# Macaron block: ternary-weight gated FFNs around grouped-query attention

A Trainium2 kernel in Tile, and a series of changes to it. Each change is traced through the code, then its result is given.

During the first FFN, `ternary_weights` loads each hidden block of weights into `w`, quantizes it through `wb`, `wq` and `wneg` on the scalar, vector and gpsimd engines, and stores PE-transposed copies in the constants `w_guT` and `w_pT`. For each batch the kernel runs an FFN, attention, and a second FFN, all updating the resident `x` tiles. Attention projects q, k and v, applies rope, and for each of eight key heads builds transposed `qT` and `kT` tiles whose extra row carries the negated row maximum against a one. Scores go through PSUM to an `Exp` on the scalar engine, `weigh` accumulates weighted values and row sums in `o`, and `divide` normalises the result back into `q`. Tile derives the waits on tiles from the tiles' readers and writers, and each tag reuses its own slots.

## The inputs

The reference program's inputs, by name, type and shape:

~~~text
L0_attn_x: float32 [4, 1024, 512]
L0_attn_Wq: float32 [512, 512]
L0_attn_bq: float32 [512]
L0_attn_Wk: float32 [128, 512]
L0_attn_bk: float32 [128]
L0_attn_Wv: float32 [128, 512]
L0_attn_bv: float32 [128]
L0_attn_Wo: float32 [512, 512]
L0_attn_bo: float32 [512]
L0_ffn_w_gate_up: float32 [4096, 512]
L0_ffn_w_proj: float32 [512, 2048]
~~~

## The kernel

This version passes the check below.

~~~python
from contextlib import ExitStack
import numpy as np
import concourse.bass as bass
import concourse.tile as tile
from concourse import mybir
from concourse._compat import with_exitstack
from concourse.masks import make_identity
F32 = mybir.dt.float32
BF16 = mybir.dt.bfloat16
AF = mybir.ActivationFunctionType
ALU = mybir.AluOpType
AX = mybir.AxisListType
PSUM = bass.MemoryType.PSUM
P = 128
D = 512
H = 2048
HQ, HKV, HD = 32, 8, 16
G = HQ // HKV
SLOT = 32
GROUP = 64
ROPE_BASE = 10000.0
LN_EPS = 1e-5
RMS_EPS = float(np.finfo(np.float32).eps)
DC = D // P
HC = H // P
@with_exitstack
def tile_macaron_block(
    ctx: ExitStack,
    tc: tile.TileContext,
    x: bass.AP,
    wq: bass.AP,
    bq: bass.AP,
    wk: bass.AP,
    bk: bass.AP,
    wv: bass.AP,
    bv: bass.AP,
    wo: bass.AP,
    bo: bass.AP,
    w_gate_up: bass.AP,
    w_proj: bass.AP,
    cos: bass.AP,
    sin: bass.AP,
    out: bass.AP,
):
    nc = tc.nc
    B, T, _ = x.shape
    NT = T // P
    NB = T // 512
    KV = HKV * HD
    const = ctx.enter_context(tc.tile_pool(name="const", bufs=1))
    xpool = ctx.enter_context(tc.tile_pool(name="xpool", bufs=NT))
    small = ctx.enter_context(tc.tile_pool(name="small", bufs=4))
    ident = const.tile([P, P], F32, name="ident")
    make_identity(nc, ident)
    ident16 = const.tile([P, P], BF16, name="ident16")
    nc.vector.tensor_copy(ident16, ident)
    ones = const.tile([P, 1], F32, name="ones")
    nc.gpsimd.memset(ones, 1.0)
    mhalf = const.tile([P, 4], F32, name="mhalf")
    nc.gpsimd.memset(mhalf, -0.5)
    b_qkv = const.tile([P, D + 2 * KV], F32, name="b_qkv")
    b_o = const.tile([P, D], F32, name="b_o")
    cos_sb = const.tile([P, NT, HD], F32, name="cos_sb")
    sin_sb = const.tile([P, NT, HD], F32, name="sin_sb")
    w_qkvT = const.tile([P, DC, D + 2 * KV], F32, name="w_qkvT")
    w_oT = const.tile([P, DC, D], F32, name="w_oT")
    w_guT = [const.tile([P, DC, 2, P], F32, name=f"w_guT{c}") for c in range(HC)]
    w_pT = [const.tile([P, D], F32, name=f"w_pT{c}") for c in range(HC)]
    xt = {}
    def load_x(b, i):
        t = xpool.tile([P, D], F32, tag="x", name=f"x_{b}_{i}")
        nc.sync.dma_start(t, x[b, i * P : (i + 1) * P, :])
        xt[b, i] = t
    def ternary_weights(hc, wp, ps):
        w = wp.tile([P, 12, P], F32, tag="w", name=f"w_{hc}")
        r = slice(hc * P, (hc + 1) * P)
        ru = slice(H + hc * P, H + (hc + 1) * P)
        nc.sync.dma_start(w[:, 0:4, :], w_gate_up[r, :].rearrange("p (c k) -> p c k", k=P))
        nc.sync.dma_start(w[:, 4:8, :], w_gate_up[ru, :].rearrange("p (c k) -> p c k", k=P))
        nc.sync.dma_start(w[:, 8:12, :], w_proj[:, r].rearrange("(c p) k -> p c k", p=P))
        ng = 12 * P // GROUP
        grouped = "p c (a k) -> p (c a) k"
        wb = wp.tile([P, 12, P], BF16, tag="wb", name=f"wb_{hc}")
        nc.scalar.copy(wb, w)
        wbg = wb.rearrange(grouped, k=GROUP)
        mean = small.tile([P, ng], F32, tag="wmean", name=f"wmean_{hc}")
        nc.vector.tensor_reduce(mean, wbg, AX.X, ALU.add, apply_absolute_value=True)
        scale = small.tile([P, ng], BF16, tag="wscale", name=f"wscale_{hc}")
        nc.vector.tensor_scalar(scale, mean, 1.0 / GROUP, 1e-8, ALU.mult, ALU.max)
        hi = small.tile([P, ng], F32, tag="whi", name=f"whi_{hc}")
        nc.vector.tensor_scalar(hi, scale, 257.0 / 512.0, None, ALU.mult)
        lo = small.tile([P, ng], F32, tag="wlo", name=f"wlo_{hc}")
        nc.vector.tensor_scalar(lo, scale, -257.0 / 512.0, None, ALU.mult)
        wide = [P, ng, GROUP]
        q = wp.tile([P, ng, GROUP], BF16, tag="wq", name=f"wq_{hc}")
        nc.vector.tensor_tensor(q, wbg, hi.unsqueeze(2).to_broadcast(wide), ALU.is_gt)
        neg = wp.tile([P, ng, GROUP], BF16, tag="wneg", name=f"wneg_{hc}", bufs=1)
        nc.vector.tensor_tensor(neg, wbg, lo.unsqueeze(2).to_broadcast(wide), ALU.is_lt)
        nc.gpsimd.tensor_tensor(q, q, neg, ALU.subtract)
        nc.gpsimd.tensor_tensor(q, q, scale.unsqueeze(2).to_broadcast(wide), ALU.mult)
        nc.gpsimd.tensor_tensor(q, q, wbg, ALU.subtract)
        nc.vector.tensor_tensor(q, q, wbg, ALU.add)
        qc = q.rearrange("p (c a) k -> p c (a k)", c=12)
        for part in range(3):
            pt = ps.tile([P, DC, P], BF16, tag="gu", name=f"pw_{hc}_{part}")
            for c in range(DC):
                nc.tensor.transpose(pt[:, c, :], qc[:, part * DC + c, :], ident16)
            if part < 2:
                nc.scalar.copy(w_guT[hc][:, :, part, :], pt)
            else:
                nc.vector.tensor_copy(w_pT[hc].rearrange("p (c k) -> p c k", k=P), pt)
    def attention_weights(wp, ps, tag):
        rows = [(wq, w_qkvT, 0, DC), (wk, w_qkvT, D, 1), (wv, w_qkvT, D + KV, 1), (wo, w_oT, 0, DC)]
        for n, (src, dst, at, tiles) in enumerate(rows):
            for r in range(tiles):
                w = wp.tile([P, D], F32, tag="wa", name=f"wa_{n}_{r}")
                nc.sync.dma_start(w, src[r * P : (r + 1) * P, :])
                pt = ps.tile([P, DC, P], F32, tag=tag, name=f"pwa_{n}_{r}")
                for c in range(DC):
                    nc.tensor.transpose(pt[:, c, :], w[:, c * P : (c + 1) * P], ident)
                nc.vector.tensor_copy(dst[:, :, at + r * P : at + (r + 1) * P], pt)
        for src, at, n in ((bq, 0, D), (bk, D, KV), (bv, D + KV, KV)):
            nc.sync.dma_start(b_qkv[:, at : at + n], src.partition_broadcast(P))
        nc.sync.dma_start(b_o, bo.partition_broadcast(P))
        nc.sync.dma_start(cos_sb, cos)
        nc.sync.dma_start(sin_sb, sin)
    def inverse_root(dst, src, n):
        nc.gpsimd.tensor_tensor(dst, src, mhalf[:, :n], ALU.pow)
    def normalized(tiles, label, wp, ps, tag, dsts):
        n = len(tiles)
        mv = small.tile([P, n, 2], F32, tag="mv", name=f"mv_{label}")
        for i, t in enumerate(tiles):
            st = small.tile([P, 6], F32, tag="st", name=f"st_{label}_{i}")
            nc.vector.bn_stats(st, t)
            nc.vector.bn_aggr(mv[:, i, :], st)
        var = small.tile([P, n], F32, tag="var", name=f"var_{label}")
        nc.vector.tensor_scalar(var, mv[:, :, 1], LN_EPS, None, ALU.add)
        rstd = small.tile([P, n], F32, tag="rstd", name=f"rstd_{label}")
        inverse_root(rstd, var, n)
        for i, t in enumerate(tiles):
            xn = wp.tile([P, D], F32, tag="xn", name=f"xn_{label}_{i}")
            nc.vector.tensor_scalar(
                xn, t, mv[:, i, 0:1], rstd[:, i : i + 1], ALU.subtract, ALU.mult
            )
            pt = ps.tile([P, DC, P], F32, tag=tag, name=f"pxn_{label}_{i}")
            for c in range(DC):
                nc.tensor.transpose(pt[:, c, :], xn[:, c * P : (c + 1) * P], ident)
            nc.scalar.copy(dsts[i], pt)
    def ffn(b, which, before=None):
        with tc.tile_pool(name=f"f{b}{which}", bufs=2) as wp, tc.tile_pool(
            name=f"fp{b}{which}", bufs=4, space=PSUM
        ) as ps:
            for tb in range(NB):
                label = f"{which}_{b}_{tb}"
                tiles = [xt[b, tb * 4 + i] for i in range(4)]
                xT = wp.tile([P, DC, 512], F32, tag="xT", name=f"xT_{label}")
                dsts = [xT[:, :, i * P : (i + 1) * P] for i in range(4)]
                normalized(tiles, label, wp, ps, "gu", dsts)
                po = [ps.tile([P, D], F32, tag="po", name=f"po_{label}_{i}") for i in range(4)]
                acc = wp.tile([P, 512], F32, tag="acc", name=f"acc_{label}")
                def project(hc, h):
                    for i in range(4):
                        nc.tensor.matmul(
                            po[i],
                            lhsT=h[:, i * P : (i + 1) * P],
                            rhs=w_pT[hc],
                            start=(hc == 0),
                            stop=(hc == HC - 1),
                        )
                last = None
                for hc in range(HC):
                    if before is not None and tb == 0:
                        before(hc, wp, ps)
                    gu = []
                    for part in range(2):
                        pg = ps.tile([P, 512], F32, tag="gu", name=f"gu_{label}_{hc}_{part}")
                        for c in range(DC):
                            nc.tensor.matmul(
                                pg,
                                lhsT=w_guT[hc][:, c, part, :],
                                rhs=xT[:, c, :],
                                start=(c == 0),
                                stop=(c == DC - 1),
                            )
                        gu.append(pg)
                    if last is not None:
                        project(*last)
                    sg = wp.tile([P, 512], F32, tag="sg", name=f"sg_{label}_{hc}")
                    nc.scalar.activation(sg, gu[0], AF.Silu)
                    h = wp.tile([P, 512], F32, tag="h", name=f"h_{label}_{hc}", bufs=3)
                    nc.vector.tensor_tensor(h, sg, gu[1], ALU.mult)
                    if hc == 0:
                        nc.gpsimd.tensor_tensor(acc, h, h, ALU.mult)
                    else:
                        sq = wp.tile([P, 512], F32, tag="sq", name=f"sq_{label}_{hc}")
                        nc.gpsimd.tensor_tensor(sq, h, h, ALU.mult)
                        nc.gpsimd.tensor_tensor(acc, acc, sq, ALU.add)
                    last = hc, h
                project(*last)
                pq = ps.tile([P, 4], F32, tag="gu", name=f"pq_{label}")
                for i in range(4):
                    nc.tensor.matmul(
                        pq[:, i : i + 1],
                        lhsT=acc[:, i * P : (i + 1) * P],
                        rhs=ones,
                        start=True,
                        stop=True,
                    )
                ms = small.tile([P, 4], F32, tag="ms", name=f"ms_{label}")
                nc.vector.tensor_scalar(ms, pq, 1.0 / H, RMS_EPS, ALU.mult, ALU.add)
                inv = small.tile([P, 4], F32, tag="inv", name=f"inv_{label}")
                inverse_root(inv, ms, 4)
                half = small.tile([P, 4], F32, tag="half", name=f"half_{label}")
                nc.vector.tensor_scalar(half, inv, 0.5, None, ALU.mult)
                for i, t in enumerate(tiles):
                    nc.vector.scalar_tensor_tensor(
                        t, po[i], half[:, i : i + 1], t, ALU.mult, ALU.add
                    )
                    if which == "z":
                        at = (tb * 4 + i) * P
                        nc.sync.dma_start(out[b, at : at + P, :], t)
                        if b + 1 < B:
                            load_x(b + 1, tb * 4 + i)
    def attention(b):
        with tc.tile_pool(name=f"a{b}", bufs=1) as keep:
            q = keep.tile([P, NT, D], F32, name=f"q_{b}")
            ks = keep.tile([P, NT, HKV, HD], F32, name=f"ks_{b}")
            vs = keep.tile([P, NT, HKV, SLOT], F32, name=f"vs_{b}")
            nc.gpsimd.memset(vs[:, :, :, HD:], 1.0)
            with tc.tile_pool(name=f"ai{b}", bufs=2) as wp, tc.tile_pool(
                name=f"aip{b}", bufs=2, space=PSUM
            ) as ps:
                for i in range(NT):
                    xT = wp.tile([P, DC, P], F32, tag="xT", name=f"axT_{b}_{i}")
                    normalized([xt[b, i]], f"a_{b}_{i}", wp, ps, "pt", [xT])
                    pq = ps.tile([P, D], F32, tag="pq", name=f"pq_{b}_{i}")
                    pkv = ps.tile([P, 2 * KV], F32, tag="pkv", name=f"pkv_{b}_{i}")
                    for pd, cols in ((pq, slice(0, D)), (pkv, slice(D, D + 2 * KV))):
                        for c in range(DC):
                            nc.tensor.matmul(
                                pd,
                                lhsT=xT[:, c, :],
                                rhs=w_qkvT[:, c, cols],
                                start=(c == 0),
                                stop=(c == DC - 1),
                            )
                    NH = HQ + HKV
                    qk = wp.tile([P, NH, HD], F32, tag="qk", name=f"qk_{b}_{i}")
                    qkf = qk.rearrange("p h d -> p (h d)")
                    nc.vector.tensor_tensor(qkf[:, :D], pq, b_qkv[:, :D], ALU.add)
                    nc.vector.tensor_tensor(
                        qkf[:, D:], pkv[:, :KV], b_qkv[:, D : D + KV], ALU.add
                    )
                    nc.vector.tensor_tensor(
                        vs[:, i, :, :HD],
                        pkv[:, KV:].rearrange("p (h d) -> p h d", d=HD),
                        b_qkv[:, D + KV :].rearrange("p (h d) -> p h d", d=HD),
                        ALU.add,
                    )
                    hh = HD // 2
                    c_all = cos_sb[:, i, :].unsqueeze(1).to_broadcast([P, NH, HD])
                    s_lo = sin_sb[:, i, :hh].unsqueeze(1).to_broadcast([P, NH, hh])
                    s_hi = sin_sb[:, i, hh:].unsqueeze(1).to_broadcast([P, NH, hh])
                    rot = wp.tile([P, NH, HD], F32, tag="rot", name=f"rot_{b}_{i}")
                    nc.gpsimd.tensor_tensor(rot[:, :, :hh], qk[:, :, hh:], s_lo, ALU.mult)
                    nc.gpsimd.tensor_tensor(rot[:, :, hh:], qk[:, :, :hh], s_hi, ALU.mult)
                    qc = wp.tile([P, NH, HD], F32, tag="qc", name=f"qc_{b}_{i}")
                    nc.vector.tensor_tensor(qc, qk, c_all, ALU.mult)
                    nc.vector.tensor_tensor(
                        q[:, i, :].rearrange("p (h d) -> p h d", d=HD),
                        qc[:, :HQ, :],
                        rot[:, :HQ, :],
                        ALU.add,
                    )
                    nc.gpsimd.tensor_tensor(
                        ks[:, i, :, :], qc[:, HQ:, :], rot[:, HQ:, :], ALU.add
                    )
            with tc.tile_pool(name=f"ac{b}", bufs=2) as wp, tc.tile_pool(
                name=f"acp{b}", bufs=3, space=PSUM
            ) as ps:
                heads(b, q, ks, vs, keep, wp, ps)
            with tc.tile_pool(name=f"ao{b}", bufs=2) as wp, tc.tile_pool(
                name=f"aop{b}", bufs=2, space=PSUM
            ) as ps:
                for i in range(NT):
                    pt = ps.tile([P, DC, P], F32, tag="pt", name=f"pat_{b}_{i}")
                    for c in range(DC):
                        nc.tensor.transpose(pt[:, c, :], q[:, i, c * P : (c + 1) * P], ident)
                    aT = wp.tile([P, DC, P], F32, tag="aT", name=f"aT_{b}_{i}")
                    nc.scalar.copy(aT, pt)
                    pa = ps.tile([P, D], F32, tag="pa", name=f"pa_{b}_{i}")
                    for c in range(DC):
                        nc.tensor.matmul(
                            pa,
                            lhsT=aT[:, c, :],
                            rhs=w_oT[:, c, :],
                            start=(c == 0),
                            stop=(c == DC - 1),
                        )
                    ao = wp.tile([P, D], F32, tag="ao", name=f"ao_{b}_{i}")
                    nc.vector.tensor_tensor(ao, pa, b_o, ALU.add)
                    nc.gpsimd.tensor_tensor(xt[b, i], xt[b, i], ao, ALU.add)
    def heads(b, q, ks, vs, keep, wp, ps):
        qs = wp.tile([P, NT, G, SLOT], F32, tag="qs", name=f"qs_{b}", bufs=1)
        nc.gpsimd.memset(qs[:, :, :, HD:], 0.0)
        kr = wp.tile([P, NT, G, SLOT], F32, tag="kr", name=f"kr_{b}", bufs=1)
        nc.gpsimd.memset(kr[:, :, :, HD:], 1.0)
        qT, kT, pm = {}, {}, {}
        def turn_queries(g, n):
            pt = ps.tile([P, NT, P], F32, tag="s", name=f"pqT_{b}_{g}_{n}")
            for i in range(NT):
                nc.tensor.transpose(
                    pt[:, i, :], qs[:, i, :, :].rearrange("p j s -> p (j s)"), ident
                )
            nc.scalar.copy(qT[g], pt.rearrange("p i t -> p (i t)"))
        def build(g):
            cols = slice(g * G * HD, (g + 1) * G * HD)
            nc.gpsimd.tensor_copy(
                qs[:, :, :, :HD], q[:, :, cols].rearrange("p i (j d) -> p i j d", d=HD)
            )
            qT[g] = wp.tile([P, T], F32, tag="qT", name=f"qT_{b}_{g}")
            kT[g] = wp.tile([P, T], F32, tag="kT", name=f"kT_{b}_{g}")
            pm[g] = wp.tile([P, NT, G, 2], F32, tag="pm", name=f"pm_{b}_{g}")
            turn_queries(g, 0)
            nc.gpsimd.tensor_copy(
                kr[:, :, :, :HD], ks[:, :, g : g + 1, :].to_broadcast([P, NT, G, HD])
            )
            pt = ps.tile([P, NT, P], F32, tag="s", name=f"pkT_{b}_{g}")
            for i in range(NT):
                nc.tensor.transpose(
                    pt[:, i, :], kr[:, i, :, :].rearrange("p j s -> p (j s)"), ident
                )
            nc.vector.tensor_copy(kT[g], pt.rearrange("p i t -> p (i t)"))
        def maxima(g, n):
            i, pair, kh = n // 4, n // 2 % 2, n % 2
            s = ps.tile([P, 2, 512], F32, tag="s", name=f"sm_{b}_{g}_{n}")
            for e in range(2):
                r = (2 * pair + e) * SLOT
                nc.tensor.matmul(
                    s[:, e, :],
                    lhsT=qT[g][r : r + HD, i * P : (i + 1) * P],
                    rhs=kT[g][r : r + HD, kh * 512 : (kh + 1) * 512],
                    start=True,
                    stop=True,
                )
            nc.vector.tensor_reduce(
                pm[g][:, i, 2 * pair : 2 * pair + 2, kh], s, AX.X, ALU.max
            )
        def subtract_maxima(g):
            nc.vector.tensor_reduce(qs[:, :, :, HD], pm[g], AX.X, ALU.max, negate=True)
            turn_queries(g, 1)
        NM = NT * 4
        build(0)
        for n in range(NM):
            maxima(0, n)
        subtract_maxima(0)
        o = None
        due = []
        def weigh(g, qh, kc, pair, e):
            nonlocal o
            if kc == 0 and pair == 0:
                o = ps.tile([P, 512], F32, tag="o", name=f"o_{b}_{g}_{qh}", bufs=1)
            for n in range(2):
                j = 2 * pair + n
                nc.tensor.matmul(
                    o[j * SLOT : (j + 1) * SLOT, :],
                    lhsT=vs[:, kc, g, :],
                    rhs=e[:, n, :],
                    start=(kc == 0),
                    stop=(kc == NT - 1),
                )
            if kc == NT - 1 and pair == 1:
                oT = wp.tile([P, 512], F32, tag="oT", name=f"oT_{b}_{g}_{qh}", bufs=1)
                nc.vector.tensor_copy(oT, o)
                due.append((g, qh, oT))
        def divide(g, qh, oT):
            pt = ps.tile([P, 4, G, SLOT], F32, tag="t", name=f"t_{b}_{g}_{qh}", bufs=1)
            for i in range(4):
                nc.tensor.transpose(
                    pt[:, i, :, :].rearrange("p j s -> p (j s)"),
                    oT[:, i * P : (i + 1) * P],
                    ident,
                )
            rec = small.tile([P, 4, G], F32, tag="rec", name=f"rec_{b}_{g}_{qh}")
            nc.vector.reciprocal(rec, pt[:, :, :, HD])
            cols = slice(g * G * HD, (g + 1) * G * HD)
            nc.vector.tensor_tensor(
                q[:, qh * 4 : (qh + 1) * 4, cols].rearrange("p i (j d) -> p i j d", d=HD),
                pt[:, :, :, :HD],
                rec.unsqueeze(3).to_broadcast([P, 4, G, HD]),
                ALU.mult,
            )
        for g in range(HKV):
            steps = [(qh, kc) for qh in range(NB) for kc in range(NT)]
            more = g + 1 < HKV
            done = 0
            if more:
                build(g + 1)
            for n, (qh, kc) in enumerate(steps):
                es = []
                for pair in range(2):
                    s = ps.tile([P, 2, 512], F32, tag="s", name=f"s_{b}_{g}_{n}_{pair}")
                    for e in range(2):
                        r = (2 * pair + e) * SLOT
                        nc.tensor.matmul(
                            s[:, e, :],
                            lhsT=kT[g][r : r + HD + 1, kc * P : (kc + 1) * P],
                            rhs=qT[g][r : r + HD + 1, qh * 512 : (qh + 1) * 512],
                            start=True,
                            stop=True,
                        )
                    w = wp.tile([P, 2, 512], F32, tag="e", name=f"e_{b}_{g}_{n}_{pair}", bufs=3)
                    nc.scalar.activation(w, s, AF.Exp, scale=1.0 / HD**0.5)
                    es.append(w)
                want = min(NM, -(-NM * (n + 1) // (len(steps) - 2))) if more else 0
                if done < want:
                    maxima(g + 1, done)
                    done += 1
                if due:
                    divide(*due.pop())
                for pair in range(2):
                    weigh(g, qh, kc, pair, es[pair])
                while done < want:
                    maxima(g + 1, done)
                    done += 1
                if more and n == len(steps) - 2:
                    subtract_maxima(g + 1)
        divide(*due.pop())
    for i in range(NT):
        load_x(0, i)
    with tc.tile_pool(name="wstage", bufs=2) as stage:
        ffn(0, "a", before=lambda hc, _, ps: ternary_weights(hc, stage, ps))
    with tc.tile_pool(name="wattn", bufs=3) as stage, tc.tile_pool(
        name="wattnp", bufs=2, space=PSUM
    ) as ps:
        attention_weights(stage, ps, "wat")
    for b in range(B):
        if b > 0:
            ffn(b, "a")
        attention(b)
        ffn(b, "z")
def rope_tables(t):
    f = np.float32
    inv = f(1.0) / f(ROPE_BASE) ** (np.arange(0, HD, 2, dtype=f) / f(HD))
    ang = np.arange(t, dtype=f)[:, None] * inv[None, :].astype(f)
    c, s = np.cos(ang), np.sin(ang)
    tables = np.concatenate([c, c], 1), np.concatenate([-s, s], 1)
    return [
        np.ascontiguousarray(a.astype(f).reshape(t // P, P, HD).transpose(1, 0, 2)) for a in tables
    ]
_INS = [
    "L0_attn_x",
    "L0_attn_Wq",
    "L0_attn_bq",
    "L0_attn_Wk",
    "L0_attn_bk",
    "L0_attn_Wv",
    "L0_attn_bv",
    "L0_attn_Wo",
    "L0_attn_bo",
    "L0_ffn_w_gate_up",
    "L0_ffn_w_proj",
]
def kernel(**inputs):
    import concourse.bacc as bacc
    from concourse.bass_utils import run_bass_kernel_spmd as run
    nc = bacc.Bacc("TRN2", target_bir_lowering=False, num_devices=1)
    arrays = {f"in_{n}_dram": np.ascontiguousarray(inputs[n]) for n in _INS}
    shape = arrays["in_L0_attn_x_dram"].shape
    arrays["cos_dram"], arrays["sin_dram"] = rope_tables(shape[1])
    args = [
        nc.dram_tensor(n, a.shape, mybir.dt.from_np(a.dtype), kind="ExternalInput").ap()
        for n, a in arrays.items()
    ]
    args.append(nc.dram_tensor("out_0_dram", shape, F32, kind="ExternalOutput").ap())
    with tile.TileContext(nc) as tc:
        tile_macaron_block(tc, *args)
    r = run(nc, [arrays], core_ids=[0])
    return r.results[0]["out_0_dram"]
~~~

## The check

Each version is built for the chip and then run in the instruction-level simulator with its race detector on. The run must end, and the outputs must be finite and agree with the reference within bounds. A version can fail by a data race (a PSUM bank conflict among them), a semaphore race, a deadlock, NaN or inf, wrong values, a read of memory that it has not written, or a refusal by the build. The simulator fills memory that was never written with NaN and refuses most reads of bytes that still belong to an earlier tile. Tile gives a tile its slot at its first write; tiles of one tag take their slots in the order in which the code first writes them, while other ready work may be reordered; a deadlock over slots is found when the kernel is built.

## Change 1, to the kernel above

~~~diff
--- before.py
+++ after.py
@@ -75,9 +75,9 @@
         w = wp.tile([P, 12, P], F32, tag="w", name=f"w_{hc}")
         r = slice(hc * P, (hc + 1) * P)
         ru = slice(H + hc * P, H + (hc + 1) * P)
-        nc.sync.dma_start(w[:, 0:4, :], w_gate_up[r, :].rearrange("p (c k) -> p c k", k=P))
-        nc.sync.dma_start(w[:, 4:8, :], w_gate_up[ru, :].rearrange("p (c k) -> p c k", k=P))
-        nc.sync.dma_start(w[:, 8:12, :], w_proj[:, r].rearrange("(c p) k -> p c k", p=P))
+        nc.scalar.dma_start(w[:, 0:4, :], w_gate_up[r, :].rearrange("p (c k) -> p c k", k=P))
+        nc.scalar.dma_start(w[:, 4:8, :], w_gate_up[ru, :].rearrange("p (c k) -> p c k", k=P))
+        nc.scalar.dma_start(w[:, 8:12, :], w_proj[:, r].rearrange("(c p) k -> p c k", p=P))
         ng = 12 * P // GROUP
         grouped = "p c (a k) -> p (c a) k"
         wb = wp.tile([P, 12, P], BF16, tag="wb", name=f"wb_{hc}")
@@ -114,16 +114,16 @@
         for n, (src, dst, at, tiles) in enumerate(rows):
             for r in range(tiles):
                 w = wp.tile([P, D], F32, tag="wa", name=f"wa_{n}_{r}")
-                nc.sync.dma_start(w, src[r * P : (r + 1) * P, :])
+                nc.scalar.dma_start(w, src[r * P : (r + 1) * P, :])
                 pt = ps.tile([P, DC, P], F32, tag=tag, name=f"pwa_{n}_{r}")
                 for c in range(DC):
                     nc.tensor.transpose(pt[:, c, :], w[:, c * P : (c + 1) * P], ident)
                 nc.vector.tensor_copy(dst[:, :, at + r * P : at + (r + 1) * P], pt)
         for src, at, n in ((bq, 0, D), (bk, D, KV), (bv, D + KV, KV)):
-            nc.sync.dma_start(b_qkv[:, at : at + n], src.partition_broadcast(P))
-        nc.sync.dma_start(b_o, bo.partition_broadcast(P))
-        nc.sync.dma_start(cos_sb, cos)
-        nc.sync.dma_start(sin_sb, sin)
+            nc.scalar.dma_start(b_qkv[:, at : at + n], src.partition_broadcast(P))
+        nc.scalar.dma_start(b_o, bo.partition_broadcast(P))
+        nc.scalar.dma_start(cos_sb, cos)
+        nc.scalar.dma_start(sin_sb, sin)
     def inverse_root(dst, src, n):
         nc.gpsimd.tensor_tensor(dst, src, mhalf[:, :n], ALU.pow)
     def normalized(tiles, label, wp, ps, tag, dsts):
~~~

The loads of the FFN weights in `ternary_weights` and of the attention weights, biases and rope tables in `attention_weights` are issued from `nc.scalar` instead of `nc.sync`. Two things are to be checked: whether no load queued on the scalar engine waits for a `w` slot that only later scalar work can free, and whether `nc.scalar.copy(wb, w)` starts only after all three loads into `w` have landed.

`w` and `wb` have two slots each in `wstage`. The loads for block hc reuse the slot of block hc - 2, whose only reader is `nc.scalar.copy(wb, w)`. A DMA's wait sits on the issuing sequencer, so a waiting load holds the scalar work behind it. The copy it waits for stands earlier in the code, and the load gets its slot only after that copy's release. That copy needs its own three loads and a `wb` slot that vector and gpsimd work of block hc - 4 releases. `wa` has three slots, freed by PE transposes whose `pt` slots `nc.vector.tensor_copy` frees. The biases and tables are written once. No scalar wait points at later scalar work.

The loads fill chunks `0:4`, `4:8` and `8:12`; the copy reads all 12. A shared queue does not order them: the Trainium skill's "DMA: Bandwidth & Descriptors" says that only the full 16 increments mean the data has landed. Tile records the copy's dependence on all three writes and makes it wait for each one's completion.

Verdict: it passes the check.

Result: the version passed the check.

## Change 2, on top of change 1

~~~diff
--- before.py
+++ after.py
@@ -273,7 +273,7 @@
                         ALU.add,
                     )
                     nc.gpsimd.tensor_tensor(
-                        ks[:, i, :, :], qc[:, HQ:, :], rot[:, HQ:, :], ALU.add
+                        ks[:, i, :, :HD], qc[:, HQ:, :], rot[:, HQ:, :], ALU.add
                     )
             with tc.tile_pool(name=f"ac{b}", bufs=2) as wp, tc.tile_pool(
                 name=f"acp{b}", bufs=3, space=PSUM
@@ -354,8 +354,13 @@
         for n in range(NM):
             maxima(0, n)
         subtract_maxima(0)
+        due = []
+        def run_due(now):
+            while due and due[0][0] <= now:
+                due.pop(0)[1]()
+        clock = 0
+        pending = None
         o = None
-        due = []
         def weigh(g, qh, kc, pair, e):
             nonlocal o
             if kc == 0 and pair == 0:
@@ -372,7 +377,7 @@
             if kc == NT - 1 and pair == 1:
                 oT = wp.tile([P, 512], F32, tag="oT", name=f"oT_{b}_{g}_{qh}", bufs=1)
                 nc.vector.tensor_copy(oT, o)
-                due.append((g, qh, oT))
+                due.append((clock + 2, lambda: divide(g, qh, oT)))
         def divide(g, qh, oT):
             pt = ps.tile([P, 4, G, SLOT], F32, tag="t", name=f"t_{b}_{g}_{qh}", bufs=1)
             for i in range(4):
@@ -391,41 +396,37 @@
                 ALU.mult,
             )
         for g in range(HKV):
-            steps = [(qh, kc) for qh in range(NB) for kc in range(NT)]
-            more = g + 1 < HKV
+            steps = [(qh, kc, pair) for qh in range(NB) for kc in range(NT) for pair in range(2)]
             done = 0
-            if more:
+            if g + 1 < HKV:
                 build(g + 1)
-            for n, (qh, kc) in enumerate(steps):
-                es = []
-                for pair in range(2):
-                    s = ps.tile([P, 2, 512], F32, tag="s", name=f"s_{b}_{g}_{n}_{pair}")
-                    for e in range(2):
-                        r = (2 * pair + e) * SLOT
-                        nc.tensor.matmul(
-                            s[:, e, :],
-                            lhsT=kT[g][r : r + HD + 1, kc * P : (kc + 1) * P],
-                            rhs=qT[g][r : r + HD + 1, qh * 512 : (qh + 1) * 512],
-                            start=True,
-                            stop=True,
-                        )
-                    w = wp.tile([P, 2, 512], F32, tag="e", name=f"e_{b}_{g}_{n}_{pair}", bufs=3)
-                    nc.scalar.activation(w, s, AF.Exp, scale=1.0 / HD**0.5)
-                    es.append(w)
-                want = min(NM, -(-NM * (n + 1) // (len(steps) - 2))) if more else 0
-                if done < want:
-                    maxima(g + 1, done)
-                    done += 1
-                if due:
-                    divide(*due.pop())
-                for pair in range(2):
-                    weigh(g, qh, kc, pair, es[pair])
-                while done < want:
-                    maxima(g + 1, done)
-                    done += 1
-                if more and n == len(steps) - 2:
-                    subtract_maxima(g + 1)
-        divide(*due.pop())
+            for n, (qh, kc, pair) in enumerate(steps):
+                s = ps.tile([P, 2, 512], F32, tag="s", name=f"s_{b}_{g}_{n}")
+                for e in range(2):
+                    r = (2 * pair + e) * SLOT
+                    nc.tensor.matmul(
+                        s[:, e, :],
+                        lhsT=kT[g][r : r + HD + 1, kc * P : (kc + 1) * P],
+                        rhs=qT[g][r : r + HD + 1, qh * 512 : (qh + 1) * 512],
+                        start=True,
+                        stop=True,
+                    )
+                e = wp.tile([P, 2, 512], F32, tag="e", name=f"e_{b}_{g}_{n}", bufs=3)
+                nc.scalar.activation(e, s, AF.Exp, scale=1.0 / HD**0.5)
+                if pending is not None:
+                    weigh(*pending)
+                pending = g, qh, kc, pair, e
+                run_due(clock)
+                clock += 1
+                if g + 1 < HKV:
+                    want = min(NM, -(-NM * (n + 1) // (len(steps) - 4)))
+                    while done < want:
+                        maxima(g + 1, done)
+                        done += 1
+                    if n == len(steps) - 2:
+                        subtract_maxima(g + 1)
+        weigh(*pending)
+        run_due(clock + 2)
     for i in range(NT):
         load_x(0, i)
     with tc.tile_pool(name="wstage", bufs=2) as stage:
~~~

The attention loop now steps through one `pair` at a time, delays each `weigh` by one step through `pending`, and runs `divide` from a clocked `due` list. Two things are to be checked: whether each `divide` runs once with its own `g`, `qh` and `oT` before that slot is rewritten, and whether each `e` tile keeps its exponentials until the delayed `weigh` reads them.

The two 512-wide halves `kh` make T = 1024, so NT = 8, NB = 2 and a group has 32 steps. The lambda captures `weigh`'s own parameters `g` and `qh` and its local `oT`, not loop variables. Step 15 ends `qh` 0; its `weigh` runs at step 16 and its `divide` is due at step 18. Step 31 is weighed at step 0 of the next group and divided at step 2. After the last group `run_due(clock + 2)` empties the list. `pop(0)` removes each entry once. The next `oT` copy comes 14 steps after a `divide`, and its write to the single slot waits for that `divide`'s transposes. `divide` writes only columns of group g, which `build(g)` has already read.

The loop index `e` is rebound to the tile before `nc.scalar.activation` and `pending`. Step n's tile is read by `weigh` at step n + 1. With three slots, step n + 3 rewrites it, and that `Exp` waits for both matmuls of the earlier `weigh`. `ks` ends in HD elements, so `:HD` names them all.

Verdict: it passes the check.

Result: the version passed the check.

## Change 3, on top of change 2

~~~diff
--- before.py
+++ after.py
@@ -94,7 +94,7 @@
         wide = [P, ng, GROUP]
         q = wp.tile([P, ng, GROUP], BF16, tag="wq", name=f"wq_{hc}")
         nc.vector.tensor_tensor(q, wbg, hi.unsqueeze(2).to_broadcast(wide), ALU.is_gt)
-        neg = wp.tile([P, ng, GROUP], BF16, tag="wneg", name=f"wneg_{hc}", bufs=1)
+        neg = wp.tile([P, ng, GROUP], BF16, tag="wneg", name=f"wneg_{hc}")
         nc.vector.tensor_tensor(neg, wbg, lo.unsqueeze(2).to_broadcast(wide), ALU.is_lt)
         nc.gpsimd.tensor_tensor(q, q, neg, ALU.subtract)
         nc.gpsimd.tensor_tensor(q, q, scale.unsqueeze(2).to_broadcast(wide), ALU.mult)
@@ -273,7 +273,7 @@
                         ALU.add,
                     )
                     nc.gpsimd.tensor_tensor(
-                        ks[:, i, :, :HD], qc[:, HQ:, :], rot[:, HQ:, :], ALU.add
+                        ks[:, i, :, :], qc[:, HQ:, :], rot[:, HQ:, :], ALU.add
                     )
             with tc.tile_pool(name=f"ac{b}", bufs=2) as wp, tc.tile_pool(
                 name=f"acp{b}", bufs=3, space=PSUM
~~~

The `wneg` tile loses its `bufs=1` and takes the pool's two slots, and the write of `ks` drops its explicit `:HD` slice. Two things are to be checked: whether the second `wneg` slot fits in SBUF beside the constants, `xpool` and the FFN pool open with `wstage`, and whether `ks[:, i, :, :]` names exactly the elements that the rotated keys fill.

`ffn(0, "a", ...)` runs inside the `wstage` block, so `wstage` and `f0a` are live together above `const`, `xpool` and `small`. In bytes per partition without padding, `w_guT` is 16 × 4,096, `w_pT` 16 × 2,048, `w_qkvT` 12,288, `w_oT` 8,192 and the other constants 6,932: 125,716. T = 1024, from the two halves `kh`, gives `xpool` 8 × 2,048 = 16,384. Four slots of every `small` tag take 2,144. `wstage` now holds two slots of `w` (6,144) and of `wb`, `wq` and `wneg` (3,072 each): 30,720. `f0a` holds two of `xT` (8,192), of `xn`, `acc`, `sg` and `sq` (2,048 each) and three of `h`: 38,912.

The sum is 213,876. The Trainium skill's "SBUF — State Buffer" leaves about 208 KiB after the DMA scratch. `f0a` lacks about 1,000 bytes, and padding only adds to that.

`ks` is `[P, NT, HKV, HD]`, so `:` and `:HD` name the same 16 elements. That place holds, but the pool has no room.

Verdict: the build refuses it.

Result: the version was refused by the build.

~~~text
ValueError: Not enough space for pool "f0a" with 38 kb per partition, max_allocated=0 in MemoryType.SB. There was 36.53125 kb per partition left
  Pool allocated at kernel.py:150
  line 478, in kernel: tile_macaron_block(tc, *args)
~~~

## Change 4, on top of change 2

~~~diff
--- before.py
+++ after.py
@@ -273,7 +273,7 @@
                         ALU.add,
                     )
                     nc.gpsimd.tensor_tensor(
-                        ks[:, i, :, :HD], qc[:, HQ:, :], rot[:, HQ:, :], ALU.add
+                        ks[:, i, :, :], qc[:, HQ:, :], rot[:, HQ:, :], ALU.add
                     )
             with tc.tile_pool(name=f"ac{b}", bufs=2) as wp, tc.tile_pool(
                 name=f"acp{b}", bufs=3, space=PSUM
@@ -322,9 +322,6 @@
             kT[g] = wp.tile([P, T], F32, tag="kT", name=f"kT_{b}_{g}")
             pm[g] = wp.tile([P, NT, G, 2], F32, tag="pm", name=f"pm_{b}_{g}")
             turn_queries(g, 0)
-            nc.gpsimd.tensor_copy(
-                kr[:, :, :, :HD], ks[:, :, g : g + 1, :].to_broadcast([P, NT, G, HD])
-            )
             pt = ps.tile([P, NT, P], F32, tag="s", name=f"pkT_{b}_{g}")
             for i in range(NT):
                 nc.tensor.transpose(
~~~

The copy of a group's keys from `ks` into `kr` is removed from `build`, and the write of `ks` drops its `:HD` slice. Two things are to be checked: whether `ks[:, i, :, :]` covers the same elements as the sliced form, and whether `kr[:, :, :, :HD]` holds the keys of group `g` when the transposes that feed `kT[g]` read it.

`ks` is `keep.tile([P, NT, HKV, HD], ...)` with HD = 16, so `ks[:, i, :, :]` and the form with `:HD` name the same 8 × 16 elements. The rotated keys reach `ks` intact.

The one remaining write to `kr` is `nc.gpsimd.memset(kr[:, :, :, HD:], 1.0)`, columns 16 to 31 of each 32-wide slot. It gives `kr` its slot. The deleted copy was the only write of columns 0 to 15 and the only read of `ks`. `const`, `xpool` and `small` hold 144,244 bytes per partition; `wstage` and `f0a` earlier used 66,560 of the other roughly 68,600, so the 4,096-byte `kr` slot falls on leftovers of closed pools.

The transposes read all of `kr[:, i, :, :]`, so rows `r : r + HD` of `kT[g]` are those leftovers, the same for all eight groups. `maxima` and the score matmuls multiply true queries by them. The softmax is normalised over scores that contain no key, and the attention output is wrong.

Verdict: it gives wrong values.

Result: the version gave wrong values.

~~~text
output 0 (4, 1024, 512): relative error 9.135e-01 (under 2e-2 is asked for); farthest at (0, 78, 225): -3.455995559692383 for 4.982632160186768
~~~

## Change 5, to the kernel above

~~~diff
--- before.py
+++ after.py
@@ -94,7 +94,7 @@
         wide = [P, ng, GROUP]
         q = wp.tile([P, ng, GROUP], BF16, tag="wq", name=f"wq_{hc}")
         nc.vector.tensor_tensor(q, wbg, hi.unsqueeze(2).to_broadcast(wide), ALU.is_gt)
-        neg = wp.tile([P, ng, GROUP], BF16, tag="wneg", name=f"wneg_{hc}", bufs=1)
+        neg = wp.tile([P, ng, GROUP], BF16, tag="wneg", name=f"wneg_{hc}")
         nc.vector.tensor_tensor(neg, wbg, lo.unsqueeze(2).to_broadcast(wide), ALU.is_lt)
         nc.gpsimd.tensor_tensor(q, q, neg, ALU.subtract)
         nc.gpsimd.tensor_tensor(q, q, scale.unsqueeze(2).to_broadcast(wide), ALU.mult)
~~~

The `wneg` tile in `ternary_weights` drops its `bufs=1`, so its tag takes the two slots that the `wstage` pool gives by default. Two things are to be checked: whether a `wneg` slot is rewritten only after the gpsimd subtract has read its earlier tile, and whether the second slot fits in SBUF beside the constants, `xpool`, `small` and the FFN pool.

`neg` is written by the vector engine's `ALU.is_lt` and read once, by `nc.gpsimd.tensor_tensor(q, q, neg, ALU.subtract)`. With two slots, block hc rewrites the slot of block hc - 2, and that write waits for the release which follows the earlier subtract. The order holds.

`ffn(0, "a", ...)` runs inside the `wstage` block, so both pools need room at once. Per partition and without padding, `const` takes 125,716 bytes, of which `w_guT` is 65,536 and `w_pT` 32,768. The two halves `kh` give T = 1024, so `xpool` takes 8 × 2,048 = 16,384, and `small` takes 2,144. `wstage` takes 2 × 6,144 for `w` and 2 × 3,072 each for `wb`, `wq` and now `wneg`: 30,720. Of the about 208 KiB usable, about 37,900 bytes remain.

`f0a` needs two slots of `xT` at 8,192, two each of `xn`, `acc`, `sg` and `sq` at 2,048, and three of `h` at 2,048: 38,912. It is about 1,000 bytes short before any padding, so its allocation fails.

Verdict: the build refuses it.

Result: the version was refused by the build.

~~~text
ValueError: Not enough space for pool "f0a" with 38 kb per partition, max_allocated=0 in MemoryType.SB. There was 36.53125 kb per partition left
  Pool allocated at kernel.py:150
  line 477, in kernel: tile_macaron_block(tc, *args)
~~~

## Change 6, on top of change 2

~~~diff
--- before.py
+++ after.py
@@ -94,7 +94,7 @@
         wide = [P, ng, GROUP]
         q = wp.tile([P, ng, GROUP], BF16, tag="wq", name=f"wq_{hc}")
         nc.vector.tensor_tensor(q, wbg, hi.unsqueeze(2).to_broadcast(wide), ALU.is_gt)
-        neg = wp.tile([P, ng, GROUP], BF16, tag="wneg", name=f"wneg_{hc}", bufs=1)
+        neg = wp.tile([P, ng, GROUP], BF16, tag="wneg", name=f"wneg_{hc}")
         nc.vector.tensor_tensor(neg, wbg, lo.unsqueeze(2).to_broadcast(wide), ALU.is_lt)
         nc.gpsimd.tensor_tensor(q, q, neg, ALU.subtract)
         nc.gpsimd.tensor_tensor(q, q, scale.unsqueeze(2).to_broadcast(wide), ALU.mult)
@@ -224,7 +224,8 @@
     def attention(b):
         with tc.tile_pool(name=f"a{b}", bufs=1) as keep:
             q = keep.tile([P, NT, D], F32, name=f"q_{b}")
-            ks = keep.tile([P, NT, HKV, HD], F32, name=f"ks_{b}")
+            ks = keep.tile([P, NT, HKV, SLOT], F32, name=f"ks_{b}")
+            nc.gpsimd.memset(ks[:, :, :, HD:], 1.0)
             vs = keep.tile([P, NT, HKV, SLOT], F32, name=f"vs_{b}")
             nc.gpsimd.memset(vs[:, :, :, HD:], 1.0)
             with tc.tile_pool(name=f"ai{b}", bufs=2) as wp, tc.tile_pool(
@@ -303,8 +304,6 @@
     def heads(b, q, ks, vs, keep, wp, ps):
         qs = wp.tile([P, NT, G, SLOT], F32, tag="qs", name=f"qs_{b}", bufs=1)
         nc.gpsimd.memset(qs[:, :, :, HD:], 0.0)
-        kr = wp.tile([P, NT, G, SLOT], F32, tag="kr", name=f"kr_{b}", bufs=1)
-        nc.gpsimd.memset(kr[:, :, :, HD:], 1.0)
         qT, kT, pm = {}, {}, {}
         def turn_queries(g, n):
             pt = ps.tile([P, NT, P], F32, tag="s", name=f"pqT_{b}_{g}_{n}")
@@ -322,13 +321,12 @@
             kT[g] = wp.tile([P, T], F32, tag="kT", name=f"kT_{b}_{g}")
             pm[g] = wp.tile([P, NT, G, 2], F32, tag="pm", name=f"pm_{b}_{g}")
             turn_queries(g, 0)
-            nc.gpsimd.tensor_copy(
-                kr[:, :, :, :HD], ks[:, :, g : g + 1, :].to_broadcast([P, NT, G, HD])
-            )
             pt = ps.tile([P, NT, P], F32, tag="s", name=f"pkT_{b}_{g}")
             for i in range(NT):
                 nc.tensor.transpose(
-                    pt[:, i, :], kr[:, i, :, :].rearrange("p j s -> p (j s)"), ident
+                    pt[:, i, :],
+                    ks[:, i, g : g + 1, :].to_broadcast([P, G, SLOT]),
+                    ident,
                 )
             nc.vector.tensor_copy(kT[g], pt.rearrange("p i t -> p (i t)"))
         def maxima(g, n):
~~~

The `wneg` tag goes to two slots, `ks` is widened to `SLOT` with ones past `HD`, and `kr` is replaced by transposes of a broadcast view of `ks`. Two things are to be checked: whether the second `wneg` slot fits in SBUF beside everything live with `wstage`, and whether `nc.tensor.transpose` accepts the `[P, G, SLOT]` zero-step view as the 128 columns that `kr` supplied.

A `wneg` slot is 24 × 64 bf16 elements, 3,072 bytes, so `wstage` grows to 30,720. `const` (125,716), `xpool` (16,384) and `small` (2,144) leave about 68,600 of about 212,800 bytes, so about 37,900 remain for an FFN pool whose slots sum to 38,912. That is a fault, but here it is met only after the body has been traced.

During that trace `attention(0)` calls `heads`, and `build(0)` makes its second round of transposes. The Trainium skill's "TensorE: Matmul & The Clock Gate" gives a transpose as `in.T @ identity`, so the `ks` view is the stationary operand: partitions by columns, with one step between columns. A partition of `ks` holds 8 × 8 × 32 = 2,048 elements. The broadcast view steps 0 over G = 4, then 1 over SLOT = 32. These dimensions merge only if the outer step is 32, as in the `p (j s)` view of `kr` in the version it starts from. The 128 values are the right ones, but they need two free dimensions, so the transpose call is refused first.

Verdict: the build refuses it.

Result: the version was refused by the build.

~~~text
AssertionError: matmul: the stationary operand (lhsT) lowers to [[2048, 128], [0, 4], [1, 32]], which must be a [K, M] pattern with exactly one free dimension (got 3 dims including the partition dim); slice or rearrange lhsT so its free dims merge (the compiler back end: "RHS AP can only have one free dimension")
  line 439, in tile_macaron_block: attention(b)
  line 282, in attention: heads(b, q, ks, vs, keep, wp, ps)
  line 351, in heads: build(0)
  line 326, in build: nc.tensor.transpose(
~~~

## Change 7, on top of change 2

~~~diff
--- before.py
+++ after.py
@@ -94,7 +94,7 @@
         wide = [P, ng, GROUP]
         q = wp.tile([P, ng, GROUP], BF16, tag="wq", name=f"wq_{hc}")
         nc.vector.tensor_tensor(q, wbg, hi.unsqueeze(2).to_broadcast(wide), ALU.is_gt)
-        neg = wp.tile([P, ng, GROUP], BF16, tag="wneg", name=f"wneg_{hc}", bufs=1)
+        neg = wp.tile([P, ng, GROUP], BF16, tag="wneg", name=f"wneg_{hc}")
         nc.vector.tensor_tensor(neg, wbg, lo.unsqueeze(2).to_broadcast(wide), ALU.is_lt)
         nc.gpsimd.tensor_tensor(q, q, neg, ALU.subtract)
         nc.gpsimd.tensor_tensor(q, q, scale.unsqueeze(2).to_broadcast(wide), ALU.mult)
@@ -224,7 +224,8 @@
     def attention(b):
         with tc.tile_pool(name=f"a{b}", bufs=1) as keep:
             q = keep.tile([P, NT, D], F32, name=f"q_{b}")
-            ks = keep.tile([P, NT, HKV, HD], F32, name=f"ks_{b}")
+            ks = keep.tile([P, NT, HKV, SLOT], F32, name=f"ks_{b}")
+            nc.gpsimd.memset(ks[:, :, :, HD:], 1.0)
             vs = keep.tile([P, NT, HKV, SLOT], F32, name=f"vs_{b}")
             nc.gpsimd.memset(vs[:, :, :, HD:], 1.0)
             with tc.tile_pool(name=f"ai{b}", bufs=2) as wp, tc.tile_pool(
@@ -322,13 +323,12 @@
             kT[g] = wp.tile([P, T], F32, tag="kT", name=f"kT_{b}_{g}")
             pm[g] = wp.tile([P, NT, G, 2], F32, tag="pm", name=f"pm_{b}_{g}")
             turn_queries(g, 0)
-            nc.gpsimd.tensor_copy(
-                kr[:, :, :, :HD], ks[:, :, g : g + 1, :].to_broadcast([P, NT, G, HD])
-            )
             pt = ps.tile([P, NT, P], F32, tag="s", name=f"pkT_{b}_{g}")
             for i in range(NT):
                 nc.tensor.transpose(
-                    pt[:, i, :], kr[:, i, :, :].rearrange("p j s -> p (j s)"), ident
+                    pt[:, i, :],
+                    ks[:, i, g : g + 1, :].to_broadcast([P, G, SLOT]),
+                    ident,
                 )
             nc.vector.tensor_copy(kT[g], pt.rearrange("p i t -> p (i t)"))
         def maxima(g, n):
~~~

The `wneg` tag goes to two slots, `ks` is widened to `SLOT` with ones past `HD`, and `build` transposes a broadcast view of `ks` while `kr` stays allocated and partly filled. Two things are to be checked: whether `nc.tensor.transpose` takes the `[P, G, SLOT]` zero-step view as the 128 columns of `pt[:, i, :]`, and whether the second `wneg` slot fits in SBUF beside everything live with `wstage`.

`ks` now holds 8 × 8 × 32 = 2,048 elements per partition. `ks[:, i, g : g + 1, :].to_broadcast([P, G, SLOT])` has step 0 over G = 4 and step 1 over SLOT = 32. A PE transpose is a matmul with the data as its stationary operand, partitions by columns with one step between columns. Two free dimensions fold into 128 columns only when the outer step equals 32 × 1. The outer step here is 0, so they stay two. `kr`, whose `p (j s)` view folds, is no longer read. The call in `build(0)` is refused as the body is traced.

Space fails too. `const`, `xpool` and `small` take 144,244 bytes, and `wstage` with two `wneg` slots takes 30,720. That leaves about 37,900 of about 212,800 for FFN slots that sum to 38,912. Later, `q`, the wider `ks` and `vs` take 32,768 and the `ac0` pool, with `kr` kept, 39,424, which also exceeds the roughly 68,600 left. Here the space fault is met only after the body has been traced, so the transpose is met first.

Verdict: the build refuses it.

Result: the version was refused by the build.

~~~text
AssertionError: matmul: the stationary operand (lhsT) lowers to [[2048, 128], [0, 4], [1, 32]], which must be a [K, M] pattern with exactly one free dimension (got 3 dims including the partition dim); slice or rearrange lhsT so its free dims merge (the compiler back end: "RHS AP can only have one free dimension")
  line 441, in tile_macaron_block: attention(b)
  line 282, in attention: heads(b, q, ks, vs, keep, wp, ps)
  line 353, in heads: build(0)
  line 328, in build: nc.tensor.transpose(
~~~
